# A change to a kernel

A Trainium2 kernel in raw Bass. Each change is traced through the code before it is run; then its result is given, and at the end why.

## The inputs

From the reference program:

~~~python
kernel_name = 'mk_decoder_preln_d1_seqx_r4_866df9'
~~~

The reference program's inputs, by name, type and shape:

~~~text
x: float32 [16, 256, 256]
ctx_1024: float32 [16, 256, 256]
L0_attn_ln1_w: float32 [256]
L0_attn_Wq: float32 [256, 256]
L0_attn_Wk: float32 [256, 256]
L0_attn_Wv: float32 [256, 256]
L0_attn_rel_bias: float32 [32, 16]
L0_attn_scale: float32 [16]
L0_attn_Wo: float32 [256, 256]
L0_attn_ln2_w: float32 [256]
L0_attn_W1: float32 [256, 1024]
L0_attn_W2: float32 [1024, 256]
L0_xattn_Wq: float32 [256, 256]
L0_xattn_Wk: float32 [256, 256]
L0_xattn_Wv: float32 [256, 256]
L0_xattn_Wo: float32 [256, 256]
L0_xattn_lambda_param: float32 []
L0_xattn_ln1_g: float32 [256]
L0_xattn_ln1_b: float32 [256]
L0_xattn_ln2_g: float32 [256]
L0_xattn_ln2_b: float32 [256]
L0_xattn_ffn_w1: float32 [256, 1024]
L0_xattn_ffn_b1: float32 [1024]
L0_xattn_ffn_w2: float32 [1024, 256]
L0_xattn_ffn_b2: float32 [256]
L0_ffn_scale: float32 [256]
L0_ffn_centroids: float32 [8, 256]
L0_ffn_up_w: float32 [8, 256, 1024]
L0_ffn_down_w: float32 [8, 512, 256]
~~~

## The kernel

This version passes the check below. Parts that the changes do not touch are left out, as marked.

~~~python
from contextlib import ExitStack
import numpy as np
import concourse.bass as bass
import concourse.mybir as mybir
F32 = mybir.dt.float32
F32R = mybir.dt.float32r
F16 = mybir.dt.float16
BF16 = mybir.dt.bfloat16
I32 = mybir.dt.int32
U32 = mybir.dt.uint32
ALU = mybir.AluOpType
ACT = mybir.ActivationFunctionType
AX_X = mybir.AxisListType.X
P = 128
B, S, D = 16, 256, 256
T = S // P
C = D // P
H0, D0 = 16, 16
H1, D1 = 8, 32
HID = 1024
J = HID // P
E = 8
EH = 512
EJ = EH // P
BUCKETS = 32
NT = B * T
TILES_MAX = NT + E - 1
SHARED = 23040
QUARTERS = 4
ROUTE_IN_TILE = 25
ROUTE_EXPERTS = ROUTE_IN_TILE + QUARTERS + 3
ROUTE_ALL = ROUTE_EXPERTS + 6
RN_STEPS = 15
SCOLS = S + P + 1
GROUP = 4
TOP_BANKS = (3, 7)
COPIES = P // H0
NPA, NPB = 8, 6
def a_s(*heads):
    return ("score", "A", heads)
def b_s(*heads):
    return ("score", "B", heads)
PLAN = [a_s(0, 1), a_s(2, 3), ("lengths", "C", 0), ("out", "D", 0), ("out", "D", 1), ("rows", "C", 0)]
# ... lines 44 to 49 left out
    def add(banks, jobs):
        out.extend((job, banks[n % len(banks)]) for n, job in enumerate(jobs))
# ... lines 52 to 75 left out
UNSIGNALLED = ("A.o0", "A.o1", "B.o0", "B.o1")
BANKS, BANK_OF = {}, {}
# ... lines 78 to 80 left out
SPLIT = ("w11", "w01", "w02",)
SPLIT_FROM = 3
PHASES = [(0, 1, "P"), (1, 1, "PA"), (2, 1, "PAB"), (3, 1, "PABD"), (4, B - 4, "PABDC"), (B, 1, "ABDC"),
          (B + 1, 1, "BDC"), (B + 2, 1, "DC"), (B + 3, 1, "C")]
class Turn:
    def __init__(self, phase, k):
        self.first, self.count, self.stages = PHASES[phase]
        self.phase, self.k = phase, k
    def batch(self, stage):
        return self.k + (self.first - "PABDC".index(stage))
    def _before(self, job, counted):
        bank = [j for j in BANKS[BANK_OF[job]] if counted(j)]
        before = sum(n * sum(j[0] in st for j in bank) for _, n, st in PHASES[:self.phase])
        mine = [j for j in bank if j[0] in self.stages]
        return self.k * len(mine) + (before + mine.index(job))
    def used(self, job):
        return self._before(job, lambda j: True)
    def signalled(self, job):
        return self._before(job, lambda j: j not in UNSIGNALLED)
def build(nc, d):
    ctx = ExitStack()
    with ctx:
        _build(nc, d, ctx)
def _build(nc, d, ctx):
    def sem(name):
        return ctx.enter_context(nc.semaphore(name))
    def sbuf(stack, name, shape, dt=F32):
        return stack.enter_context(nc.sbuf_tensor(name, shape, dt))
    LONE = (mybir.EngineType.Pool, mybir.EngineType.SP)
    s_passed = {e: sem(f"waits_passed_{n}") for n, e in enumerate(LONE + (mybir.EngineType.DVE,))}
    def wait(eng, s, value, lone=False):
        if isinstance(value, int):
            if value > 0:
                eng.wait_ge(s, value)
            return
        eng.wait_ge(s, value)
        if lone or eng.engine in LONE:
            eng.sem_inc(s_passed[eng.engine], 1)
    toep = nc.dram_tensor("toep", (H0, P, 3 * P), F32, kind="Internal")
    rows_x = nc.dram_tensor("rows_x", (B * S, D), F32, kind="Internal")
    rows_skip = nc.dram_tensor("rows_skip", (B * S, D), F32, kind="Internal")
    hi_of = {name: nc.dram_tensor(f"rounded_{name}", (P, C * HID), F32, kind="Internal") for name in SPLIT}
    low_of = {name: nc.dram_tensor(f"low_{name}", (P, C * HID), F32, kind="Internal") for name in SPLIT}
    bank = [ctx.enter_context(nc.psum_tensor(f"bank{n}", [P, 512], F32)) for n in range(8)]
    bank_full = [sem(f"bank_full{n}") for n in range(8)]
    bank_free = [sem(f"bank_free{n}") for n in range(8)]
    def claim(pe, turn, job):
        wait(pe, bank_free[BANK_OF[job]], turn.used(job))
        return bank[BANK_OF[job]]
    def full(eng, turn, job):
        wait(eng, bank_full[BANK_OF[job]], turn.signalled(job) + 1)
        return bank[BANK_OF[job]]
    def taken(eng, turn, job, lone=False):
        wait(eng, bank_free[BANK_OF[job]], turn.used(job) + 1, lone)
    def f_sem(job):
        return bank_full[BANK_OF[job]]
    def e_sem(job):
        return bank_free[BANK_OF[job]]
    ident = sbuf(ctx, "ident", [P, P])
# ... lines 140 to 167 left out
        at = [first]
        def carve(name, shape, dt=F32):
            n = int(np.prod(shape[1:]))
            place[name] = at[0]
            words = n if dt not in (F16, BF16) else n // 2
            start = at[0]
            at[0] += -(-words // 8) * 8
            assert at[0] <= SHARED, f"{name} finds no room"
            view = shared[0:shape[0], start:start + words]
            if dt != F32:
                view = view.bitcast(dt)
            dims = "abcd"[:len(shape) - 1]
            return view.rearrange(f"p ({' '.join(dims)}) -> p {' '.join(dims)}", **dict(zip(dims, shape[1:])))
# ... lines 181 to 234 left out
    def doubles(stack, sizes, wanted):
        made, at = {}, 0
        for name, words in sizes:
            if name not in wanted:
                sbuf(stack, f"under_{name}", [P, words])
                continue
            alias, shape = wanted[name]
            made[alias] = sbuf(stack, alias, shape, F32R)
            if words > C * HID and name != "made0":
                sbuf(stack, f"above_{name}", [P, words - int(np.prod(shape[1:]))])
        return made
# ... lines 246 to 258 left out
    def in_a(name, shape, dt=F32):
        words = int(np.prod(shape[1:])) // (2 if dt == F16 else 1)
        in_pa.append((name, words))
        return sbuf(pa, name, shape, dt)
# ... lines 263 to 293 left out
    def flat(ap):
        return ap.rearrange("p a b -> p (a b)")
# ... lines 296 to 305 left out
    PER_BATCH = {
# ... lines 307 to 316 left out
    def after(eng, name, batch, n=None, lone=False):
        per = PER_BATCH[name]
        wait(eng, sig[name], batch * per + (per if n is None else n), lone)
# ... lines 320 to 322 left out
    def bc(ap, n):
        return ap.unsqueeze(len(ap.shape)).to_broadcast(list(ap.shape) + [n])
    def over_t(ap):
        return ap.unsqueeze(1).to_broadcast([P, T, D])
    def tok(t):
        return slice(t * P, (t + 1) * P)
    block = ctx.enter_context(nc.Block())
    ctx.enter_context(nc.allow_non_contiguous_dma(reason="a few vectors laid over partitions, once"))
    def w_view(ap):
        return ap.rearrange("(c p) n -> p c n", p=P)
    def on_all(ap):
        return ap.rearrange("(o n) -> o n", o=1).to_broadcast([P, ap.shape[0]])
    bias_loads = [(onehot, d["bucket_onehot"]), (relb[:], d["L0_attn_rel_bias"])]
# ... lines 336 to 359 left out
    BIAS_LOADED, ALL_LOADED, QK_LOADED, V_LOADED, A_LOADED, LATER_LOADED = (
        16 * len(loads) for loads in (bias_loads, setup_loads, qk_loads, v_loads, a_loads, later_loads))
    CONSTS = 9
# ... lines 363 to 365 left out
    def of_batch(tiles, b):
        one = tiles[b:b + 1] if isinstance(b, int) else tiles[bass.ds(b, 1)]
        return one.rearrange("o p t n -> (o p) t n")
    def each(eng, body, skip=0):
        for phase, (_, count, _) in list(enumerate(PHASES))[skip:]:
            if count == 1:
                body(Turn(phase, 0))
            else:
                with eng.Fori(0, count) as k:
                    body(Turn(phase, k))
# ... lines 376 to 394 left out
    down = sbuf(ctx, "down", [P, E, EJ, D])
    m_xhi = sbuf(ctx, "m_xhi", [P, 2, C, P], F32R)
    m_xlow = sbuf(ctx, "m_xlow", [P, 2, C, P], F32R)
    UP_HI_END = E * C * 2 * EH - 5 * C * S
# ... lines 399 to 401 left out
    m_row = moe("m_row", [P, 2, 2, 1], U32)
    m_token = moe("m_token", [P, 2, 1], U32)
    m_in = moe("m_in", [P, 2, D])
    m_skip = moe("m_skip", [P, 2, D])
    m_sg = moe("m_sg", [P, 2, EH])
    m_h = moe("m_h", [P, 2, EH])
    m_hT = moe("m_hT", [P, 2, EJ, P])
    m_out = moe("m_out", [P, 2, D])
# ... lines 410 to 434 left out
    BY_TILE = {"m_loaded": 16, "m_skip": 16, "m_row": 1, "m_x": 1, "m_xT": 1, "m_xl": 1, "m_up": 1, "m_silu": 1,
               "m_h": 1, "m_ht": 1, "m_hT": 1, "m_down": 1, "m_out": 1, "m_stored": 16}
    mig = [{name: sem(f"{name}{u}") for name in BY_TILE} for u in range(2)]
    def after_tile(eng, name, k, u, n=1):
        wait(eng, mig[u][name], (k + n) * BY_TILE[name])
    def phase1_over(eng):
        after(eng, "c_expert", B - 1)
        after(eng, "c_rows", B - 1)
        after(eng, "c_stored", B - 1)
    PAIRS = (TILES_MAX - 1) // 2
    H_BANK, DOWN_BANK = (6, 2), (7, 4)
    def tile_steps(eng, body):
        body(0, 2, 2, 2)
        with eng.Fori(0, PAIRS - 3) as k:
            body(k + 1, 2, 2, 2)
        body(PAIRS - 2, 2, 2, TILES_MAX - 2 * PAIRS)
        body(PAIRS - 1, 2, TILES_MAX - 2 * PAIRS, 0)
        if TILES_MAX > 2 * PAIRS:
            body(PAIRS, 1, 0, 0)
    @block.sync
    def _(sp):
        for dst, src in bias_loads:
            sp.dma_start(dst, src).then_inc(s_bias, 16)
        sp.dma_start(x_in[:], of_batch(x_tiles, 0)).then_inc(sig["a_loaded"], 16)
        for dst, src in setup_loads:
            sp.dma_start(dst, src).then_inc(s_setup_dma, 16)
        for dst, src in qk_loads:
            sp.dma_start(dst, src).then_inc(s_qk, 16)
# ... lines 463 to 475 left out
        def load_experts():
            after(sp, "b_xl", B - 1)
            for e in range(E):
                sp.dma_start(up[:, e], w_view(d["L0_ffn_up_w"][e])).then_inc(s_up[e], 16)
                sp.dma_start(down[:, e], w_view(d["L0_ffn_down_w"][e])).then_inc(s_wmoe, 16)
        def turn(it):
            if it.first == B + 1:
                load_experts()
            if it.first == SPLIT_FROM:
# ... lines 485 to 487 left out
                for name in SPLIT:
                    sp.dma_start(flat(weight_hi[name][:]).bitcast(F32), hi_of[name].ap()).then_inc(s_round[name], 16)
            if "P" in it.stages and it.first > 0:
                b = it.batch("P")
# ... lines 492 to 498 left out
            if it.first == SPLIT_FROM - 1:
                for n, name in enumerate(SPLIT):
                    sp.wait_ge(s_hi, n + 1)
                    sp.dma_start(hi_of[name].ap(), made_low[n % 2].bitcast(F32)).then_inc(s_hi_out[name], 16)
                    sp.wait_ge(s_low, n + 1)
                    sp.dma_start(low_of[name].ap(), made_low[n % 2].bitcast(F32)).then_inc(s_low_out[name], 16)
            if "A" in it.stages and it.first >= SPLIT_FROM:
                full(sp, it, f"A.s{H0 - 1}")
                sp.dma_start(flat(w01_low[:]).bitcast(F32), low_of["w01"].ap()).then_inc(s_low_in["w01"], 16)
                after(sp, "a_p_used", it.batch("A"))
                sp.dma_start(flat(w02_low[:]).bitcast(F32), low_of["w02"].ap()).then_inc(s_low_in["w02"], 16)
            if "B" in it.stages:
                after(sp, "b_p_used", it.batch("B"))
                if it.first == SPLIT_FROM - 1:
                    sp.wait_ge(s_low_out["w11"], 16)
                sp.dma_start(flat(w11_low[:]).bitcast(F32), low_of["w11"].ap()).then_inc(s_low_in["w11"], 16)
            if "C" in it.stages:
                b = it.batch("C")
# ... lines 517 to 521 left out
    def _(act):
        copy = nc.scalar.copy
# ... lines 524 to 527 left out
        def copy_tops(rounds):
            for n in rounds:
                act.wait_ge(s_top_full, n + 1)
                pair = bias_max[n // 4][:, 2 * (n % 4):2 * (n % 4) + 2]
                copy(pair, bank[TOP_BANKS[n % 2]][:].rearrange("p (h s) -> p h s", s=S)).then_inc(s_top, 1)
        copy_tops(range(4))
        def bias_exp():
            for q in range(H0 // GROUP):
                act.wait_ge(s_eb, 2 * q + 2)
                part = eb[:, GROUP * q:GROUP * q + GROUP, 0:S + P]
                nc.scalar.activation(part, part, ACT.Exp).then_inc(s_exp, 1)
        def round_aside(which):
            for n in which:
                if n == 0:
                    act.wait_ge(s_w, 4 * C + 3)
                if n == 2:
                    act.wait_ge(s_low_out[SPLIT[0]], 16)
                copy(made_low[n % 2], flat(weight[SPLIT[n]][:])).then_inc(s_hi, 1)
        def round_up_weights(which):
            for e in which:
                act.wait_ge(s_up[e], 16)
                copy(flat(up_hi[:, e]), flat(up[:, e])).then_inc(s_up_hi, 1)
        def evacuate(it, job, dst, view=None):
            src = full(act, it, job)[:]
            copy(dst, src if view is None else view(src)).then_inc(e_sem(job), 1)
        def turn(it):
            A, Bb, Dd, Cc = (st in it.stages for st in "ABDC")
            a, b, dd, c = (it.batch(st) for st in "ABDC")
            def scaled_rows():
                after(act, "c_norms", c)
                for t in range(T):
                    after(act, "c_xs", c, t + 1)
                    nc.scalar.activation(c_rows[:, t, 0:D], c_rows[:, t, 0:D], ACT.Copy, scale=c_sc[:, 6, t:t + 1]
                                         ).then_inc(sig["c_rows"], 1)
# ... lines 562 to 565 left out
            if Dd:
                copy(flat(d_qT_hi[:]), full(act, it, "D.q")[:]).then_inc(sig["d_qhi"], 1)
            if it.first == B + 2:
                after(act, "x1_kept", B - 1)
# ... lines 570 to 577 left out
            def high(job, dst):
                ps = full(act, it, job)
                copy(dst[:].rearrange("p c s -> p (c s)"), ps[:]).then_inc(sig["b_hi"], 1)
# ... lines 581 to 583 left out
            def hidden(n):
                ps = full(act, it, f"D.h{n}")
                nc.scalar.activation(b_hT[:, 2 * n], ps[:, 0:S], ACT.Relu, bias=b11[:, 2 * n:2 * n + 1])
                nc.scalar.activation(b_hT[:, 2 * n + 1], ps[:, S:], ACT.Relu,
                                     bias=b11[:, 2 * n + 1:2 * n + 2]).then_inc(e_sem(f"D.h{n}"), 1)
# ... lines 589 to 611 left out
            if A:
                if not isinstance(a, int) or a > 0:
                    after(act, "b_mv", a - 1)
                copy(x_keep[:], x_in[:]).then_inc(sig["a_kept"], 1)
                if it.first == 1:
                    bias_exp()
# ... lines 618 to 655 left out
            if Bb:
                if Dd:
                    after(act, "x1_kept2", dd)
                copy(x1_keep[:], x1[:]).then_inc(sig["x1_kept"], 1)
            if Cc:
                for t in range(T):
# ... lines 662 to 670 left out
            if A and it.first >= SPLIT_FROM:
                copy(flat(a_zT_hi[:]), full(act, it, "A.z")[:]).then_inc(sig["a_zhi"], 1)
            elif A:
                evacuate(it, "A.z", a_xnT[:].rearrange("p c s -> p (c s)"))
            if A:
# ... lines 676 to 679 left out
                for n in range(4):
                    ps = full(act, it, f"A.h{n}")
                    dst = flat(a_hT[:, 2 * n:2 * n + 2])
                    if it.first >= SPLIT_FROM:
                        nc.scalar.activation(flat(a_hT_hi[:, 2 * n:2 * n + 2]), ps[:], ACT.Relu).then_inc(sig["a_hhi"], 1)
                    else:
                        nc.scalar.activation(dst, ps[:], ACT.Relu).then_inc(e_sem(f"A.h{n}"), 1)
# ... lines 687 to 692 left out
                for t in range(T):
                    nc.scalar.activation(a_xl[:, t], x_in[:, t], ACT.Identity, scale=a_sc[:, 1, t:t + 1],
                                         bias=a_sc[:, 7, t:t + 1]).then_inc(sig["a_xl"], 1)
        each(act, turn)
        act.wait_ge(s_iota, 8)
        act.wait_ge(s_route, ROUTE_IN_TILE)
        nc.scalar.activation(number[:, :, 1], in_tile[:], ACT.Copy, scale=io_p[:, 0:1]).then_inc(s_numbered, 1)
        def transposed(k, u):
            after_tile(act, "m_x", k, u)
            copy(flat(m_xhi[:, u]), bank[u][:, 0:C * P]).then_inc(mig[u]["m_xT"], 1)
        def step(k, n, nxt, nxt2):
            for u in range(n):
                after_tile(act, "m_up", k, u)
                nc.scalar.activation(m_sg[:, u], bank[3 + 2 * u][:], ACT.Silu).then_inc(mig[u]["m_silu"], 1)
                after_tile(act, "m_ht", k, u)
                copy(m_hT[:, u].rearrange("p j s -> p (j s)"), bank[H_BANK[u]][:]).then_inc(mig[u]["m_hT"], 1)
            for u in range(nxt):
                transposed(k + 1, u)
        transposed(0, 0)
        transposed(0, 1)
        tile_steps(act, step)
    @block.gpsimd
    def _(pool):
        done = [0]
        def const(ins):
            ins.then_inc(s_const, 1)
            done[0] += 1
# ... lines 720 to 744 left out
        def power(out, in_, name):
            pool.tensor_tensor(out, in_, mhalf[:, 0:out.shape[-1]], ALU.pow).then_inc(sig[name], 1)
# ... lines 747 to 771 left out
        def layer(mv, rs, name, batch, eps):
            pool.tensor_scalar(rs[:, 0], mv[:, :, 1], eps, None, ALU.add).then_inc(sig[name], 1)
            after(pool, name, batch, 1)
            power(rs[:, 1], rs[:, 0], name)
# ... lines 776 to 826 left out
        for io, pattern, base, by_partition in (
                (io_e, [[1, E]], 0, 0), (io_t, [[P, NT]], 0, 0), (io_i, [[1, TILES_MAX]], 0, 0), (io_n, [[1, NT]], 0, 0),
                (io_r, [[1, P]], 0, 0), (io_p, [[1, 1]], 1, 1)):
            pool.iota(io[:], pattern=pattern, base=base, channel_multiplier=by_partition,
                      allow_small_or_imprecise_dtypes=True).then_inc(s_iota, 1)
        pool.memset(ones_nt[:], 1.0).then_inc(s_iota, 1)
        pool.affine_select(out=tri[:], in_=ones[:], compare_op=ALU.is_gt, fill=0.0, base=0, pattern=[[1, P]],
# ... lines 834 to 836 left out
        pool.tensor_tensor(number[:, :, 0], in_tile[:], io_n[:].unsqueeze(2).to_broadcast([P, NT, TILES_MAX]),
                           ALU.mult).then_inc(s_numbered, 1)
        def gather(dst, src, rows, name, u):
            pool.indirect_dma_start(out=dst[:, u], out_offset=None, in_=src.ap(),
                                    in_offset=bass.IndirectOffsetOnAxis(ap=rows, axis=0)
                                    ).then_inc(mig[u][name], 16)
        pool.wait_ge(s_route, ROUTE_ALL)
        for u in range(2):
            gather(m_in, rows_x, sorted_row[:, u:u + 1], "m_loaded", u)
        for u in range(2):
            gather(m_skip, rows_skip, sorted_row[:, u:u + 1], "m_skip", u)
        for u in range(2):
            after_tile(pool, "m_x", 0, u)
            gather(m_in, rows_x, sorted_row[:, 2 + u:3 + u], "m_loaded", u)
        def step(k, n, nxt, nxt2):
            for u in range(nxt2):
                after_tile(pool, "m_x", k + 1, u)
                after_tile(pool, "m_row", k, u)
                gather(m_in, rows_x, m_row[:, 0, u], "m_loaded", u)
            for u in range(n):
                after_tile(pool, "m_out", k, u)
                pool.indirect_dma_start(
                    out=d["out"], out_offset=bass.IndirectOffsetOnAxis(ap=m_token[:, u], axis=0),
                    in_=m_out[:, u], in_offset=None, bounds_check=B * S - 1, oob_is_err=False,
                ).then_inc(mig[u]["m_stored"], 16)
                if u < nxt:
                    gather(m_skip, rows_skip, m_row[:, 1, u], "m_skip", u)
        tile_steps(pool, step)
        for u in range(2):
            pool.wait_ge(mig[u]["m_stored"], 16 * ((TILES_MAX + 1 - u) // 2))
    @block.vector
    def _(dve):
        tt, ts = dve.tensor_tensor, dve.tensor_scalar
        def scale_rows(w, n, loaded, value):
            dve.wait_ge(loaded, value)
            for c in range(C):
                ts(w[:, c], w[:, c], ln0[:, n, c:c + 1], None, ALU.mult).then_inc(s_w, 1)
        def scale_b_weights():
            dve.wait_ge(s_later, LATER_LOADED)
            ts(w1q[:], w1q[:], float(D1) ** -0.5, None, ALU.mult).then_inc(s_w, 1)
            dve.wait_ge(s_lam, 4)
            ts(w1o[:], w1o[:], lam[:, 0:1], None, ALU.mult).then_inc(s_w, 1)
        def fold_gain():
            dve.wait_ge(s_fold, 1)
            tt(b11[:], bank[0][:, 0:J], b11[:], ALU.add).then_inc(s_w, 1)
            for c in range(C):
                ts(w11[:, c], w11[:, c], gain1[:, 0, c:c + 1], None, ALU.mult).then_inc(s_w, 1)
        def subtract_maxima():
            for q in range(H0 // GROUP):
                if q % 2 == 0:
                    dve.wait_ge((s_tp, s_tp2)[q // 2], 16 * T)
                dve.wait_ge(s_top, 2 * q + 2)
                heads = slice(GROUP * q, GROUP * q + GROUP)
                top = bias_max[q // 2][:, GROUP * (q % 2):GROUP * (q % 2) + GROUP]
                tt(eb[:, heads, S:S + P], eb[:, heads, P:S], top[:, :, 0:P], ALU.subtract).then_inc(s_eb, 1)
                dve.wait_ge(s_eb, 2 * q + 1)
                tt(eb[:, heads, 0:S], eb[:, heads, 0:S], top, ALU.subtract).then_inc(s_eb, 1)
        def low_parts(which):
            for n in which:
                dve.wait_ge(s_hi, n + 1)
                dve.wait_ge(s_hi_out[SPLIT[n]], 16)
                tt(made_low[n % 2], flat(weight[SPLIT[n]][:]), made_low[n % 2].bitcast(F32), ALU.subtract).then_inc(s_low, 1)
        def rest_of_up(halves):
            for n in halves:
                e, c_ = n // C, n % C
                if c_ == 0:
                    dve.wait_ge(s_up_hi, e + 1)
                ins = tt(up_low[:, e, c_], up[:, e, c_], up_hi[:, e, c_].bitcast(F32), ALU.subtract)
            ins.then_inc(s_up_low, len(halves) // C)
        def rest(it, job, dst, hi, name, n=None):
            ps = full(dve, it, job)
            first = SPLIT_FROM - 1 if name[0] == "a" else 0
            wait(dve, sig[name], (it.batch("D" if name == "d_qhi" else "A") - first) * PER_BATCH[name] + (n or 1))
            if n:
                ins = dve.scalar_tensor_tensor(flat(dst), ps[:], 0.0, flat(hi).bitcast(F32), ALU.max, ALU.subtract)
            else:
                ins = tt(flat(dst), ps[:], flat(hi).bitcast(F32), ALU.subtract)
            ins.then_inc(e_sem(job), 1)
        def rest_of_hidden(it, which):
            for n in which:
                part = slice(2 * n, 2 * n + 2)
                rest(it, f"A.h{n}", a_hT_low[:, part], a_hT_hi[:, part], "a_hhi", n + 1)
        def stats(x, st, mv, s_stats, s_mv, batch):
            for t in range(T):
                dve.bn_stats(st[:, t], x[:, t]).then_inc(sig[s_stats], 1)
            for t in range(T):
                after(dve, s_stats, batch, t + 1, lone=True)
                dve.bn_aggr(mv[:, t], st[:, t]).then_inc(sig[s_mv], 1)
        def shifted(out, x, mv, scale, name):
            for t in range(T):
                ts(out[:, t], x[:, t], mv[:, t, 0:1], scale[:, t:t + 1], ALU.subtract,
                   ALU.mult).then_inc(sig[name], 1)
# ... lines 929 to 954 left out
        def turn(it):
            A, Bb, Dd, Cc = (st in it.stages for st in "ABDC")
            a, b, dd, c = (it.batch(st) for st in "ABDC")
            def nearest():
                after(dve, "c_nx", c)
                for t in range(T):
                    ts(c_tmp[:, t], cnorm[:], c_nx[:, t:t + 1], None, ALU.add).then_inc(sig["c_tmp"], 1)
                after(dve, "c_tmp", c)
                ps = full(dve, it, "C.dist")
                tt(c_nd[:], ps[:, 0:T * E].rearrange("p (t e) -> p t e", e=E), c_tmp[:],
                   ALU.subtract).then_inc(e_sem("C.dist"), 1)
                taken(dve, it, "C.dist", lone=True)
                for t in range(T):
# ... lines 968 to 974 left out
            def low(job, n, lo, hi):
                after(dve, "b_hi", b, n)
                tt(lo[:].rearrange("p c s -> p (c s)"), bank[BANK_OF[job]][:],
                   hi[:].bitcast(F32).rearrange("p c s -> p (c s)"), ALU.subtract).then_inc(e_sem(job), 1)
            def inverse_lengths(a, between):
                x, xh, y, u, w = (a_nw[:, n] for n in range(5))
                step = [0]
                def link(ins, ready=True):
                    ins.then_inc(sig["a_rn"], 1)
                    step[0] += 1
                    if ready:
                        after(dve, "a_rn", a, step[0])
# ... lines 987 to 1009 left out
            def low_k():
                if Bb:
                    low("B.k", 1, b_kl, b_kh)
# ... lines 1013 to 1016 left out
            def heads(t):
                ps = bank[BANK_OF[f"A.qk{t}"]]
                tt(a_hat[:, t].rearrange("p (h d) -> p h d", d=D0), ps[:].rearrange("p (h d) -> p h d", d=D0),
                   bc(a_rn[:, t], D0), ALU.mult).then_inc(e_sem(f"A.qk{t}"), 1)
# ... lines 1021 to 1027 left out
            def maxima(jobs):
                for n in jobs if Bb else ():
                    ps = full(dve, it, f"B.m{n}")
                    dve.tensor_reduce(b_nm[:, n // 4, :, n % 4, 0:1], ps[:].rearrange("p (m s) -> p m s", s=S), AX_X,
                                      ALU.max, negate=True).then_inc(e_sem(f"B.m{n}"), 1)
# ... lines 1033 to 1160 left out
        dve.wait_ge(s_lam, 1)
        ts(lam[:, 1:2], lam[:, 1:2], 1.0, None, ALU.add).then_inc(s_lam, 1)
        dve.wait_ge(s_lam, 2)
        dve.reciprocal(lam[:, 2:3], lam[:, 1:2]).then_inc(s_lam, 1)
        dve.wait_ge(s_lam, 3)
        ts(lam[:, 0:1], lam[:, 2:3], -1.0, 1.0, ALU.mult, ALU.add).then_inc(s_lam, 1)
        dve.wait_ge(s_pe_setup, 2)
        ts(cent_t[:].rearrange("p c e -> p (c e)"), bank[1][:, 0:C * E], 2.0, None, ALU.mult).then_inc(s_cent, 1)
        dve.wait_ge(s_cent, 1)
        tt(cent_sq[:], cent_t[:], cent_t[:], ALU.mult).then_inc(s_cent, 1)
        dve.wait_ge(s_pe_setup, 3)
        ts(cnorm[:], bank[2][:, 0:E], 0.25, None, ALU.mult).then_inc(s_cent, 1)
        dve.wait_ge(s_cent, 3)
        dve.wait_ge(s_sc, 2)
        dve.wait_ge(s_qk, QK_LOADED)
        for c in range(C):
            ts(w0qk[:, c], w0qk[:, c], ln0[:, 0, c:c + 1], None, ALU.mult).then_inc(s_w, 1)
        scale_rows(w0v, 0, s_v, V_LOADED)
        dve.wait_ge(s_const, CONSTS)
# ... lines 1180 to 1184 left out
        def chain(ins):
            ins.then_inc(s_route, 1)
            link[0] += 1
            dve.wait_ge(s_route, link[0])
        def over(ap, n, m):
            return ap.unsqueeze(1).to_broadcast([P, n, m])
        chain(tt(oh[:], bc(expert_of[:], E), over(io_e[:], NT, E), ALU.is_equal))
# ... lines 1192 to 1225 left out
        chain(ts(r_id[:, 1], found[:, 0], float(P), -1.0, ALU.mult, ALU.add))
        chain(tt(r_id[:, 2], r_id[:, 0], found[:, 1], ALU.add))
        chain(tt(r_id[:, 2], r_id[:, 2], r_id[:, 1], ALU.add))
        chain(ts(r_id[:, 3], r_id[:, 2], float(B * S - 1), None, ALU.min))
        chain(dve.tensor_copy(sorted_row[:], r_id[:, 3]))
        assert link[0] == ROUTE_ALL
        rest_of_up(range(12, 16))
        def rest_of_rows(k, u):
            after_tile(dve, "m_xT", k, u)
            tt(flat(m_xlow[:, u]), bank[u][:, 0:C * P], flat(m_xhi[:, u]).bitcast(F32), ALU.subtract
               ).then_inc(mig[u]["m_xl"], 1)
        for u in range(2):
            rest_of_rows(0, u)
        def of_tile(which, i):
            return r_id[:, which, i:i + 1] if isinstance(i, int) else r_id[:, which, bass.ds(i, 1)]
        def step(k, n, nxt, nxt2):
            for u in range(n):
                after_tile(dve, "m_silu", k, u)
                tt(m_h[:, u], bank[2 + 2 * u][:], m_sg[:, u], ALU.mult).then_inc(mig[u]["m_h"], 1)
            for u in range(nxt2):
                after_tile(dve, "m_loaded", k + 1, u)
                ts(m_row[:, 0, u], of_tile(3, 2 * k + 4 + u), 1.0, None, ALU.mult).then_inc(mig[u]["m_row"], 1)
            for u in range(n):
                after_tile(dve, "m_stored", k, u, 0)
                ts(m_token[:, u], of_tile(2, 2 * k + u), 1.0, None, ALU.mult)
                after_tile(dve, "m_down", k, u)
                after_tile(dve, "m_skip", k, u)
                if u < nxt:
                    ts(m_row[:, 1, u], of_tile(3, 2 * k + 2 + u), 1.0, None, ALU.mult)
                tt(m_out[:, u], bank[DOWN_BANK[u]][:, 0:D], m_skip[:, u], ALU.add).then_inc(mig[u]["m_out"], 1)
                if u == 0:
                    for v in range(nxt):
                        rest_of_rows(k + 1, v)
        tile_steps(dve, step)
    @block.tensor
    def _(pe):
        mm = nc.tensor.matmul
        def product(out, lhsT, rhs, first=True, last=True, **kw):
            return mm(out, lhsT=lhsT, rhs=rhs, start=first, stop=last, **kw)
        pe.wait_ge(s_relb, 1)
        product(bank[0][:, 0:S], relb_rows.rearrange("b h g -> b (h g)"), onehot).then_inc(s_pe_setup, 1)
        pe.wait_ge(s_setup_dma, ALL_LOADED)
        pe.wait_ge(s_const, CONSTS)
# ... lines 1269 to 1275 left out
        def spread_tops(rounds):
            for n in rounds:
                if n >= 2:
                    pe.wait_ge(s_top, n - 1)
                for h in (2 * n, 2 * n + 1):
                    row = ident[:, COPIES * h:COPIES * h + 1].to_broadcast([P, P])
                    ins = product(bank[TOP_BANKS[n % 2]][:, h % 2 * S:h % 2 * S + S], row, top_rows)
                ins.then_inc(s_top_full, 1)
# ... lines 1284 to 1287 left out
        def transposes(it, job, x):
            ps = claim(pe, it, job)
            for c in range(C):
                for t in range(T):
                    ins = nc.tensor.transpose(ps[:, c * S + t * P:c * S + (t + 1) * P], x[:, t, c * P:(c + 1) * P],
                                              ident[:])
            ins.then_inc(f_sem(job), 1)
        def rows_out(it, job, xT, w, of_tile=tok):
            ps = claim(pe, it, job)
            for t in range(T):
                for c in range(C):
                    ins = product(ps[:, t * D:(t + 1) * D], xT[:, c, of_tile(t)], w[:, c, :], c == 0, c == C - 1)
            ins.then_inc(f_sem(job), 1)
        def cols_out(it, job, xT, w, first_chunk):
            ps = claim(pe, it, job)
            for m in range(2):
                for c in range(C):
                    at = (first_chunk + m) * P
                    ins = product(ps[:, m * S:(m + 1) * S], w[:, c, at:at + P], xT[:, c, :], c == 0, c == C - 1)
            ins.then_inc(f_sem(job), 1)
# ... lines 1308 to 1321 left out
        def scores_a(it, heads):
            rows = {n: slice(64 * (n % 2), 64 * (n % 2) + 64) for n in heads}
            ps = {n: claim(pe, it, f"A.s{n}") for n in heads}
            for n in heads:
                product(ps[n][:, 0:S], a_kT[rows[n], n // 2, 0:P], a_qT[rows[n], n // 2, :])
            for n in heads:
                product(ps[n][:, S:SCOLS], a_kT[rows[n], n // 2, P:], a_qT[rows[n], n // 2, 0:SCOLS - S]
                        ).then_inc(f_sem(f"A.s{n}"), 1)
# ... lines 1330 to 1412 left out
            def rough(jobs):
                ps = {n: claim(pe, it, f"B.m{n}") for n in jobs}
                for m in range(C):
                    for n in jobs:
                        r = 32 * (n % 4)
                        ins = product(ps[n][:, m * S:(m + 1) * S], b_qh[r:r + 32, m, tok(n // 4)],
                                      b_kh[r:r + 32, m, :])
                        if m == C - 1:
                            ins.then_inc(f_sem(f"B.m{n}"), 1)
# ... lines 1422 to 1459 left out
            def out_eighth(n):
                if n == 0:
                    claim(pe, it, "D.out")
                t, ps = n // 4, bank[BANK_OF["D.out"]]
                for j in range(2 * (n % 4), 2 * (n % 4) + 2):
                    if t == 0 and j % 2 == 0:
                        taken(pe, it, f"D.h{j // 2}")
                    ins = product(ps[:, t * D:(t + 1) * D], b_hT[:, j, tok(t)], w12[:, j, :], j == 0, j == J - 1)
                if n == 7:
                    ins.then_inc(f_sem("D.out"), 1)
# ... lines 1470 to 1553 left out
        flat = oh[:].rearrange("p n e -> p (n e)")
        product(bank[0][:, 0:NT * E], tri[:], flat)
        product(bank[1][:, 0:NT * E], ones[:], flat).then_inc(s_pp, 1)
        pe.wait_ge(s_numbered, 2)
        for n in range(NT):
            if n % (NT // QUARTERS) == 0:
                pe.wait_ge(s_route, ROUTE_IN_TILE + 1 + n // (NT // QUARTERS))
            ins = product(bank[2][:, 0:2 * TILES_MAX], in_row[:, n], number[:, n].rearrange("p w i -> p (w i)"),
                          n == 0, n == NT - 1)
        ins.then_inc(s_pp, 1)
        pe.wait_ge(s_route, ROUTE_ALL)
        pe.wait_ge(s_wmoe, 16 * E)
        pe.wait_ge(s_up_low, E)
        def transpose_in(k, u):
            after_tile(pe, "m_loaded", k, u)
            after_tile(pe, "m_xl", k, u, 0)
            for c in range(C):
                ins = nc.tensor.transpose(bank[u][:, c * P:(c + 1) * P], m_in[:, u, c * P:(c + 1) * P], ident[:])
            ins.then_inc(mig[u]["m_x"], 1)
        transpose_in(0, 0)
        transpose_in(0, 1)
        def step(k, n, nxt, nxt2):
            expert = []
            for u in range(n):
                i = 2 * k + u
                at = tile_expert[0:1, i:i + 1] if isinstance(i, int) else tile_expert[0:1, bass.ds(i, 1)]
                expert.append(pe.value_load(at, min_val=0, max_val=E - 1))
            def up_half(u, half, x_low_new):
                for x, w_part in ((m_xhi, up_hi), (m_xhi, up_low), (m_xlow, up_hi)):
                    if x is m_xlow and x_low_new:
                        after_tile(pe, "m_xl", k, u)
                    for c in range(C):
                        w = w_part[:, bass.ds(expert[u], 1), c, half * EH:(half + 1) * EH]
                        ins = product(bank[2 + 2 * u + half][:], x[:, u, c], w.rearrange("p o n -> p (o n)"),
                                      c == 0 and x is m_xhi and w_part is up_hi, c == C - 1 and x is m_xlow)
                return ins
            def turn_hidden(u):
                after_tile(pe, "m_h", k, u)
                if u == 0:
                    after_tile(pe, "m_hT", k, 0, 0)
                for j in range(EJ):
                    ins = nc.tensor.transpose(bank[H_BANK[u]][:, j * P:(j + 1) * P], m_h[:, u, j * P:(j + 1) * P],
                                              ident[:])
                ins.then_inc(mig[u]["m_ht"], 1)
            def down_tile(u):
                after_tile(pe, "m_hT", k, u)
                if u == 0:
                    after_tile(pe, "m_out", k, 0, 0)
                for j in range(EJ):
                    w = down[:, bass.ds(expert[u], 1), j, :]
                    ins = product(bank[DOWN_BANK[u]][:, 0:D], m_hT[:, u, j], w.rearrange("p o n -> p (o n)"), j == 0,
                                  j == EJ - 1)
                ins.then_inc(mig[u]["m_down"], 1)
            after_tile(pe, "m_xT", k, 0)
            after_tile(pe, "m_h", k, 0, 0)
            after_tile(pe, "m_hT", k, 1, 0)
            up_half(0, 0, True)
            up_half(0, 1, False).then_inc(mig[0]["m_up"], 1)
            if n == 2:
                after_tile(pe, "m_xT", k, 1)
                after_tile(pe, "m_h", k, 1, 0)
                after_tile(pe, "m_out", k, 1, 0)
                up_half(1, 1, True)
            turn_hidden(0)
            if n == 2:
                up_half(1, 0, False).then_inc(mig[1]["m_up"], 1)
            down_tile(0)
            if n == 2:
                turn_hidden(1)
            for u in range(nxt):
                transpose_in(k + 1, u)
            if n == 2:
                down_tile(1)
        tile_steps(pe, step)
_INS = ["x", "ctx_1024", "L0_attn_ln1_w", "L0_attn_Wq", "L0_attn_Wk", "L0_attn_Wv", "L0_attn_rel_bias",
        "L0_attn_scale", "L0_attn_Wo", "L0_attn_ln2_w", "L0_attn_W1", "L0_attn_W2", "L0_xattn_Wq", "L0_xattn_Wk",
        "L0_xattn_Wv", "L0_xattn_Wo", "L0_xattn_lambda_param", "L0_xattn_ln1_g", "L0_xattn_ln1_b",
        "L0_xattn_ln2_g", "L0_xattn_ln2_b", "L0_xattn_ffn_w1", "L0_xattn_ffn_b1", "L0_xattn_ffn_w2",
        "L0_xattn_ffn_b2", "L0_ffn_scale", "L0_ffn_centroids", "L0_ffn_up_w", "L0_ffn_down_w"]
def bucket_onehot():
    dist = np.arange(S)
    exact = BUCKETS // 2
    safe = np.maximum(dist, 1).astype(np.float32)
    ratio = np.log(safe / np.float32(exact)) / np.float32(np.log(128 / exact)) * np.float32(BUCKETS - exact)
    bucket = np.where(dist < exact, dist, np.minimum(exact + ratio.astype(np.int32), BUCKETS - 1))
    return (np.arange(BUCKETS)[:, None] == bucket[None, :]).astype(np.float32)
def kernel(**inputs):
# ... lines 1641 to 1644 left out
    for name in _INS:
# ... lines 1646 to 1649 left out
        d[name] = nc.dram_tensor(f"in_{name}", a.shape, mybir.dt.from_np(a.dtype), kind="ExternalInput").ap()
    a = bucket_onehot()
    arrays["in_bucket_onehot"] = a
    d["bucket_onehot"] = nc.dram_tensor("in_bucket_onehot", a.shape, F32, kind="ExternalInput").ap()
    d["out"] = nc.dram_tensor("out_rows", (B * S, D), F32, kind="ExternalOutput").ap()
# ... lines 1655 to 1658 left out
~~~

## The check

Each version is built for the chip and then run in the instruction-level simulator with its race detector on. The run must end, and the outputs must be finite and agree with the reference within bounds. A version can fail by a data race, a semaphore race, a deadlock, NaN or inf, wrong values, a read of memory that it has not written, or a refusal by the build. The simulator fills memory that was never written with NaN and refuses most reads of bytes that still belong to an earlier tile. The race detector takes semaphore waits and drains, with what follows from them, as order. Queue order serves between TensorE's matmuls and transposes, except in the row-tile case below; on another engine it does not order a compute instruction's write after an earlier compute instruction's read, whatever the distance. It also counts as data races, when nothing orders them, two engines on one PSUM bank and 32-partition quadrant, reads included; two matmuls from different row tiles of one tiling mode into one bank and quadrant; and two Pool instructions in which different Q7 cores both read or both write the same 16 partitions, the cores being counted from each operand's start partition. A wait on an engine's compute instruction covers its earlier compute instructions. Most reads of SBUF or PSUM bytes last written under another tensor's name are refused, padding included.

## Change 1, to the kernel above

~~~diff
--- before.py
+++ after.py
@@ -441,16 +441,21 @@
         after(eng, "c_expert", B - 1)
         after(eng, "c_rows", B - 1)
         after(eng, "c_stored", B - 1)
-    PAIRS = (TILES_MAX - 1) // 2
-    H_BANK, DOWN_BANK = (6, 2), (7, 4)
+    PAIRS = TILES_MAX // 2
+    H_BANK = (6, 1)
+    assert TILES_MAX == 2 * PAIRS + 1
+    def x_bank(u):
+        return bank[0][:, u * C * P:(u + 1) * C * P]
+    def down_bank(u):
+        return bank[7][:, u * D:(u + 1) * D]
     def tile_steps(eng, body):
         body(0, 2, 2, 2)
-        with eng.Fori(0, PAIRS - 3) as k:
-            body(k + 1, 2, 2, 2)
-        body(PAIRS - 2, 2, 2, TILES_MAX - 2 * PAIRS)
-        body(PAIRS - 1, 2, TILES_MAX - 2 * PAIRS, 0)
-        if TILES_MAX > 2 * PAIRS:
-            body(PAIRS, 1, 0, 0)
+        body(1, 2, 2, 2)
+        with eng.Fori(0, PAIRS - 4) as k:
+            body(k + 2, 2, 2, 2)
+        body(PAIRS - 2, 2, 2, 1)
+        body(PAIRS - 1, 2, 1, 0)
+        body(PAIRS, 1, 0, 0)
     @block.sync
     def _(sp):
         for dst, src in bias_loads:
@@ -699,15 +704,16 @@
         nc.scalar.activation(number[:, :, 1], in_tile[:], ACT.Copy, scale=io_p[:, 0:1]).then_inc(s_numbered, 1)
         def transposed(k, u):
             after_tile(act, "m_x", k, u)
-            copy(flat(m_xhi[:, u]), bank[u][:, 0:C * P]).then_inc(mig[u]["m_xT"], 1)
+            copy(flat(m_xhi[:, u]), x_bank(u)).then_inc(mig[u]["m_xT"], 1)
         def step(k, n, nxt, nxt2):
-            for u in range(n):
-                after_tile(act, "m_up", k, u)
-                nc.scalar.activation(m_sg[:, u], bank[3 + 2 * u][:], ACT.Silu).then_inc(mig[u]["m_silu"], 1)
-                after_tile(act, "m_ht", k, u)
-                copy(m_hT[:, u].rearrange("p j s -> p (j s)"), bank[H_BANK[u]][:]).then_inc(mig[u]["m_hT"], 1)
-            for u in range(nxt):
-                transposed(k + 1, u)
+            for u in range(2):
+                if u < n:
+                    after_tile(act, "m_up", k, u)
+                    nc.scalar.activation(m_sg[:, u], bank[3 + 2 * u][:], ACT.Silu).then_inc(mig[u]["m_silu"], 1)
+                    after_tile(act, "m_ht", k, u)
+                    copy(m_hT[:, u].rearrange("p j s -> p (j s)"), bank[H_BANK[u]][:]).then_inc(mig[u]["m_hT"], 1)
+                if u < nxt:
+                    transposed(k + 1, u)
         transposed(0, 0)
         transposed(0, 1)
         tile_steps(act, step)
@@ -848,19 +854,26 @@
         for u in range(2):
             after_tile(pool, "m_x", 0, u)
             gather(m_in, rows_x, sorted_row[:, 2 + u:3 + u], "m_loaded", u)
+        def store(k, u, n, more):
+            after_tile(pool, "m_out", k, u, n)
+            pool.indirect_dma_start(
+                out=d["out"], out_offset=bass.IndirectOffsetOnAxis(ap=m_token[:, u], axis=0),
+                in_=m_out[:, u], in_offset=None, bounds_check=B * S - 1, oob_is_err=False,
+            ).then_inc(mig[u]["m_stored"], 16)
+            if more:
+                gather(m_skip, rows_skip, m_row[:, 1, u], "m_skip", u)
+        def next_rows(k, u):
+            after_tile(pool, "m_x", k + 1, u)
+            after_tile(pool, "m_row", k, u)
+            gather(m_in, rows_x, m_row[:, 0, u], "m_loaded", u)
         def step(k, n, nxt, nxt2):
-            for u in range(nxt2):
-                after_tile(pool, "m_x", k + 1, u)
-                after_tile(pool, "m_row", k, u)
-                gather(m_in, rows_x, m_row[:, 0, u], "m_loaded", u)
-            for u in range(n):
-                after_tile(pool, "m_out", k, u)
-                pool.indirect_dma_start(
-                    out=d["out"], out_offset=bass.IndirectOffsetOnAxis(ap=m_token[:, u], axis=0),
-                    in_=m_out[:, u], in_offset=None, bounds_check=B * S - 1, oob_is_err=False,
-                ).then_inc(mig[u]["m_stored"], 16)
-                if u < nxt:
-                    gather(m_skip, rows_skip, m_row[:, 1, u], "m_skip", u)
+            if not isinstance(k, int) or k > 0:
+                store(k, 1, 0, n == 2)
+            if nxt2 > 0:
+                next_rows(k, 0)
+            store(k, 0, 1, nxt > 0)
+            if nxt2 > 1:
+                next_rows(k, 1)
         tile_steps(pool, step)
         for u in range(2):
             pool.wait_ge(mig[u]["m_stored"], 16 * ((TILES_MAX + 1 - u) // 2))
@@ -1232,30 +1245,41 @@
         rest_of_up(range(12, 16))
         def rest_of_rows(k, u):
             after_tile(dve, "m_xT", k, u)
-            tt(flat(m_xlow[:, u]), bank[u][:, 0:C * P], flat(m_xhi[:, u]).bitcast(F32), ALU.subtract
+            tt(flat(m_xlow[:, u]), x_bank(u), flat(m_xhi[:, u]).bitcast(F32), ALU.subtract
                ).then_inc(mig[u]["m_xl"], 1)
         for u in range(2):
             rest_of_rows(0, u)
         def of_tile(which, i):
             return r_id[:, which, i:i + 1] if isinstance(i, int) else r_id[:, which, bass.ds(i, 1)]
+        def next_row(k, u):
+            after_tile(dve, "m_loaded", k + 1, u)
+            ts(m_row[:, 0, u], of_tile(3, 2 * k + 4 + u), 1.0, None, ALU.mult).then_inc(mig[u]["m_row"], 1)
+        def hidden_tile(k, u):
+            after_tile(dve, "m_silu", k, u)
+            tt(m_h[:, u], bank[2 + 2 * u][:], m_sg[:, u], ALU.mult).then_inc(mig[u]["m_h"], 1)
+        def sum_out(k, u, back, more):
+            after_tile(dve, "m_stored", k, u, -back)
+            ts(m_token[:, u], of_tile(2, 2 * k + u - 2 * back), 1.0, None, ALU.mult)
+            after_tile(dve, "m_down", k, u, 1 - back)
+            after_tile(dve, "m_skip", k, u, 1 - back)
+            if more:
+                ts(m_row[:, 1, u], of_tile(3, 2 * k + 2 + u - 2 * back), 1.0, None, ALU.mult)
+            tt(m_out[:, u], down_bank(u), m_skip[:, u], ALU.add).then_inc(mig[u]["m_out"], 1)
         def step(k, n, nxt, nxt2):
-            for u in range(n):
-                after_tile(dve, "m_silu", k, u)
-                tt(m_h[:, u], bank[2 + 2 * u][:], m_sg[:, u], ALU.mult).then_inc(mig[u]["m_h"], 1)
-            for u in range(nxt2):
-                after_tile(dve, "m_loaded", k + 1, u)
-                ts(m_row[:, 0, u], of_tile(3, 2 * k + 4 + u), 1.0, None, ALU.mult).then_inc(mig[u]["m_row"], 1)
-            for u in range(n):
-                after_tile(dve, "m_stored", k, u, 0)
-                ts(m_token[:, u], of_tile(2, 2 * k + u), 1.0, None, ALU.mult)
-                after_tile(dve, "m_down", k, u)
-                after_tile(dve, "m_skip", k, u)
-                if u < nxt:
-                    ts(m_row[:, 1, u], of_tile(3, 2 * k + 2 + u), 1.0, None, ALU.mult)
-                tt(m_out[:, u], bank[DOWN_BANK[u]][:, 0:D], m_skip[:, u], ALU.add).then_inc(mig[u]["m_out"], 1)
-                if u == 0:
-                    for v in range(nxt):
-                        rest_of_rows(k + 1, v)
+            hidden_tile(k, 0)
+            if nxt2 > 0:
+                next_row(k, 0)
+            if not isinstance(k, int) or k > 0:
+                sum_out(k, 1, 1, n == 2)
+            if nxt > 0:
+                rest_of_rows(k + 1, 0)
+            if n == 2:
+                hidden_tile(k, 1)
+            if nxt2 > 1:
+                next_row(k, 1)
+            sum_out(k, 0, 0, nxt > 0)
+            if nxt > 1:
+                rest_of_rows(k + 1, 1)
         tile_steps(dve, step)
     @block.tensor
     def _(pe):
@@ -1566,18 +1590,17 @@
         pe.wait_ge(s_up_low, E)
         def transpose_in(k, u):
             after_tile(pe, "m_loaded", k, u)
-            after_tile(pe, "m_xl", k, u, 0)
+            after_tile(pe, "m_xl", k, 1 - u, u)
             for c in range(C):
-                ins = nc.tensor.transpose(bank[u][:, c * P:(c + 1) * P], m_in[:, u, c * P:(c + 1) * P], ident[:])
+                ins = nc.tensor.transpose(x_bank(u)[:, c * P:(c + 1) * P], m_in[:, u, c * P:(c + 1) * P], ident[:])
             ins.then_inc(mig[u]["m_x"], 1)
         transpose_in(0, 0)
         transpose_in(0, 1)
         def step(k, n, nxt, nxt2):
-            expert = []
-            for u in range(n):
-                i = 2 * k + u
+            expert = {}
+            def choose(u, i):
                 at = tile_expert[0:1, i:i + 1] if isinstance(i, int) else tile_expert[0:1, bass.ds(i, 1)]
-                expert.append(pe.value_load(at, min_val=0, max_val=E - 1))
+                expert[u] = pe.value_load(at, min_val=0, max_val=E - 1)
             def up_half(u, half, x_low_new):
                 for x, w_part in ((m_xhi, up_hi), (m_xhi, up_low), (m_xlow, up_hi)):
                     if x is m_xlow and x_low_new:
@@ -1587,43 +1610,44 @@
                         ins = product(bank[2 + 2 * u + half][:], x[:, u, c], w.rearrange("p o n -> p (o n)"),
                                       c == 0 and x is m_xhi and w_part is up_hi, c == C - 1 and x is m_xlow)
                 return ins
+            def up_tile(u):
+                after_tile(pe, "m_xT", k, u)
+                after_tile(pe, "m_h", k, u, 0)
+                up_half(u, 1, True)
+                up_half(u, 0, False).then_inc(mig[u]["m_up"], 1)
             def turn_hidden(u):
                 after_tile(pe, "m_h", k, u)
-                if u == 0:
-                    after_tile(pe, "m_hT", k, 0, 0)
+                after_tile(pe, "m_hT", k, u, 0)
                 for j in range(EJ):
                     ins = nc.tensor.transpose(bank[H_BANK[u]][:, j * P:(j + 1) * P], m_h[:, u, j * P:(j + 1) * P],
                                               ident[:])
                 ins.then_inc(mig[u]["m_ht"], 1)
-            def down_tile(u):
-                after_tile(pe, "m_hT", k, u)
-                if u == 0:
-                    after_tile(pe, "m_out", k, 0, 0)
+            def down_tile(u, back):
+                after_tile(pe, "m_hT", k, u, 1 - back)
+                after_tile(pe, "m_out", k, 1 - u, 0)
                 for j in range(EJ):
-                    w = down[:, bass.ds(expert[u], 1), j, :]
-                    ins = product(bank[DOWN_BANK[u]][:, 0:D], m_hT[:, u, j], w.rearrange("p o n -> p (o n)"), j == 0,
-                                  j == EJ - 1)
+                    w = down[:, bass.ds(expert[u - 2 * back], 1), j, :]
+                    ins = product(down_bank(u), m_hT[:, u, j], w.rearrange("p o n -> p (o n)"), j == 0, j == EJ - 1)
                 ins.then_inc(mig[u]["m_down"], 1)
-            after_tile(pe, "m_xT", k, 0)
-            after_tile(pe, "m_h", k, 0, 0)
-            after_tile(pe, "m_hT", k, 1, 0)
-            up_half(0, 0, True)
-            up_half(0, 1, False).then_inc(mig[0]["m_up"], 1)
+            further = not isinstance(k, int) or k > 0
+            choose(0, 2 * k)
+            if further:
+                choose(-1, 2 * k - 1)
+            up_tile(0)
+            if further:
+                down_tile(1, 1)
             if n == 2:
-                after_tile(pe, "m_xT", k, 1)
-                after_tile(pe, "m_h", k, 1, 0)
-                after_tile(pe, "m_out", k, 1, 0)
-                up_half(1, 1, True)
+                choose(1, 2 * k + 1)
             turn_hidden(0)
+            if nxt > 0:
+                transpose_in(k + 1, 0)
             if n == 2:
-                up_half(1, 0, False).then_inc(mig[1]["m_up"], 1)
-            down_tile(0)
+                up_tile(1)
+            down_tile(0, 0)
             if n == 2:
                 turn_hidden(1)
-            for u in range(nxt):
-                transpose_in(k + 1, u)
-            if n == 2:
-                down_tile(1)
+            if nxt > 1:
+                transpose_in(k + 1, 1)
         tile_steps(pe, step)
 _INS = ["x", "ctx_1024", "L0_attn_ln1_w", "L0_attn_Wq", "L0_attn_Wk", "L0_attn_Wv", "L0_attn_rel_bias",
         "L0_attn_scale", "L0_attn_Wo", "L0_attn_ln2_w", "L0_attn_W1", "L0_attn_W2", "L0_xattn_Wq", "L0_xattn_Wk",
~~~

### Trace

1. Hunks in order.
 - Geometry: `PAIRS = TILES_MAX // 2`, `H_BANK = (6, 1)`; `x_bank(u)` is bank 0 columns 256u to 256u+255; `down_bank(u)` is the same split of bank 7. Step 1 is peeled from the loop.
 - ACT: `transposed(k + 1, u)` moves inside the u loop.
 - Pool: `store` and `next_rows`; the u=1 store moves one step later.
 - DVE: `next_row`, `hidden_tile` and `sum_out` with `back`, reordered.
 - PE: `transpose_in` waits on the other slot's `m_xl`; `choose`, `up_tile`, `down_tile(u, back)`; `down_tile(1, 1)` belongs to the previous step.

2. Trip counts. NT = 32, so TILES_MAX = 39 and PAIRS = 19; the assert holds with 39 = 2·19+1. The bodies run k = 0, 1, then `Fori(0, 15)` gives 2..16, then 17 (2,2,1), 18 (2,1,0), 19 (1,0,0). Slot 0 therefore gets 20 tiles and slot 1 gets 19. Rows requested by `next_row(k, u)` are 2k+4+u: (16,1) gives 37 and (17,0) gives 38, the last tile. Nothing is skipped or doubled.

3. Can bank 0 collide, now that both slots share it? `after_tile(pe, "m_xl", k, 1 - u, u)` makes slot 0 of tile k wait for `m_xl1 >= k`, and slot 1 wait for `m_xl0 >= k+1`. DVE's `m_xl` follows `m_xT`, which follows `m_x`. The bank thus goes PE(0,0), ACT, DVE, PE(0,1), ACT, DVE, PE(1,0). At k=0, slot 0 waits for 0 and slot 1 for 1, which `rest_of_rows(0, 0)` supplies. At k=19, `m_xl1 >= 19` is met by step 17's `rest_of_rows(18, 1)`. One accessor at a time.

4. Bank 7. `down_tile` waits `after_tile(pe, "m_out", k, 1 - u, 0)`. The down of (k−1,1) in step k waits `m_out0 >= k`, meaning (k−1,0) has been read; the down of (k,0) then waits `m_out1 >= k`, meaning (k−1,1) has been read. For k=1 the first is 1, supplied by step 0's `sum_out(0, 0, 0, ...)`. On accumulation, the Trainium skill's page on PSUM says `first_mm` clears bits over the whole bank, so two open groups would destroy each other. Here each group's four matmuls are issued contiguously and close before the other half's group begins, and cleared bits leave finished data intact.

5. Other banks. Slot 0's up product uses 2 and 3, slot 1's uses 4 and 5. `up_tile` waits `m_h[u] >= k`; that DVE multiply follows `m_silu`, so both banks have been read. The hidden transposes use 6 and 1 and both wait `m_hT[u] >= k`. Bank 1's earlier route counts and bank 0's are before `pe.wait_ge(s_route, ROUTE_ALL)`. The reading lines of the route are left out, but the chain through `ROUTE_ALL` precedes. Bank 4 no longer carries a down result, so the dropped wait on `m_out` before slot 1's up product has nothing to protect.

6. Buffers written again.
 - `m_xhi[u]` for k+1 is copied after `m_x(k+1,u)`, which PE issues after `up_tile(u)` of k; that up waited for `m_xl(k,u)`, so DVE's read is past too.
 - `m_hT1` for k is written after `m_ht(k,1)`, issued after the delayed `down_tile(1, 1)` of k−1 in the same step. The signal covers that earlier PE read.
 - `m_h[u]` for k follows `m_up(k,u)`, issued after `turn_hidden` of k−1. `m_sg` follows `m_up`, which waited on `m_h`.
 - `m_in[u]` is gathered for k+2 only after `m_x[u] >= k+2`.

7. Delayed output indices. `sum_out(k, 1, 1, ...)` uses token 2k−1, tile (k−1,1), and skip row 2k+1, tile (k,1). It waits `m_stored1 >= 16(k−1)`, `m_down1 >= k`, `m_skip1 >= 16k`. At k=1 these are 0, 1, 16, and the initial gather gives the 16. At k=10: 144, 10, 160. At k=19: 288, 19, 304, with `more` false, as tile 39 does not exist. Pool's `store(k, 1, 0, n == 2)` waits `m_out1 >= k`, then gathers the skip for (k,1). The final waits are 320 and 304, matching 20 and 19 stores.

8. Small index buffers and DMA semaphores. `m_token[u]` and `m_out[u]` are rewritten after the previous store's full count. `m_row[:, 1, u]` is rewritten after the `m_skip` count of the gather that read it; `m_row[:, 0, u]` after `m_loaded(k+1,u)`. The writes without an increment are covered by the later `m_out`. Is more than one DMA in flight on a semaphore? A next store follows an `m_out` that waited for the former; a next load follows an `m_x` that waited for the former; a next skip follows the `m_out` that used the former. Each semaphore has one transfer outstanding.

9. Is there a wait cycle? PE step k: up(k,0), down(k−1,1), turn(k,0), x(k+1,0), up(k,1), down(k,0), turn(k,1), x(k+1,1).
 - turn(k,0) needs DVE `hidden_tile(k,0)`, first in its step, after `rest_of_rows(k,1)`, whose transpose ended PE's step k−1.
 - x(k+1,0) needs the row load from Pool's step k−1. That comes after store (k−2,1), whose sum used PE's down in step k−1.
 - down(k,0) needs `sum_out` of (k−1,1), which needs down(k−1,1), earlier on PE, and `next_row(k, 0)`'s load, also from Pool's step k−1.
 - turn(k,1) needs `hidden_tile(k, 1)`, behind `rest_of_rows(k+1, 0)`; its transpose is already issued, and ACT copies it before `Silu` of (k,1).
 - x(k+1,1) needs Pool's `next_rows(k-1, 1)`, behind store (k−1,0), whose sum ended DVE's step k−1.
 Every edge goes backwards, in step 19 too, where n=1 removes the work of tile (19,1) on all engines.

10. Build matters. `expert[u - 2 * back]` is key −1 for the delayed down and 0 otherwise; both are chosen before use, and key 1 before `up_tile(1)`. `choose(-1, 2 * k - 1)` starts at 1. PE's `flat` is shadowed by a tensor view, but the changed PE code does not call it. There are more value loads, 16 printed loads against 9; the Trainium skill does not say the limit on registers, and no printed line shows one exceeded. Slices are 256 fp32 columns inside one bank.

11. Weighing. No printed place leaves an access unordered or an index off. The riskiest new access is the shared bank 0, closed by `after_tile(pe, "m_xl", k, 1 - u, u)`; next is bank 7, closed by `after_tile(pe, "m_out", k, 1 - u, 0)`. Register use on PE is the remaining doubt. The forecast is a pass.

Verdict before the run: it passes the check (chance of passing: 88 in 100).

### Result

The version passed the check. It also gave the right result on a Trainium2 chip.

## Why change 1 passed

A near version failed with a data race:

~~~text
PsumBankConflict: PSUM bank conflict (core 0): Activation READ(bank0) and the earlier PE WRITE(bank0) both use PSUM bank 0, partitions 0-31, and nothing orders them: the earlier instruction is PE instruction #6795 and engine Activation is only synchronized with PE instructions through #6793.
Prior Instruction I-6518 :  PE Matmult out=[dt.float32@bank0_set+384:[[512, 128], [1, 128]]] in=[dt.float32@ident_set:[[128, 128], [1, 128]], dt.float32@shared_set+14384:[[23040, 128], [1, 128]]] start_tensor_calc=True stop_tensor_calc=True is_transpose=True tile_size=(128, 128) tile_position=(0, 0)  update:S[m_x1]++1
[cut]
~~~

From that version to this one:

~~~diff
--- before.py
+++ after.py
@@ -1591,5 +1591,5 @@
         def transpose_in(k, u):
             after_tile(pe, "m_loaded", k, u)
-            after_tile(pe, "m_xl", k, u, 0)
+            after_tile(pe, "m_xl", k, 1 - u, u)
             for c in range(C):
                 ins = nc.tensor.transpose(x_bank(u)[:, c * P:(c + 1) * P], m_in[:, u, c * P:(c + 1) * P], ident[:])
@@ -1625,5 +1625,5 @@
             def down_tile(u, back):
                 after_tile(pe, "m_hT", k, u, 1 - back)
-                after_tile(pe, "m_out", k, u, -back)
+                after_tile(pe, "m_out", k, 1 - u, 0)
                 for j in range(EJ):
                     w = down[:, bass.ds(expert[u - 2 * back], 1), j, :]
~~~

Packing both slots' transposed inputs into bank 0, and both down results into bank 7, is the most fragile place. The rule, stated by the check and by the Trainium skill's page on PSUM, is that two engines on one bank and quadrant need an order even when their columns differ.

For bank 0 the line is `after_tile(pe, "m_xl", k, 1 - u, u)`. Slot 1 of tile k waits for `m_xl0 >= k+1`, and slot 0 for `m_xl1 >= k`. DVE raises `m_xl` after reading the bank, and it waited on `m_xT`, so ACT's copy is over too.

The near version waited on its own slot, `after_tile(pe, "m_xl", k, u, 0)`. At k = 0 that is no wait, so between `transpose_in(0, 0)` and `transpose_in(0, 1)` PE waits only for slot 1's `m_loaded`. Its message shows this kind of pair: a PE transpose into bank 0 at +384 that updates `m_x1`, against an ACT read of bank 0 synchronized only through #6793, before #6795. The ACT read is likely slot 0's copy, `transposed(0, 0)`; its operand is cut from the message.

Bank 7 is guarded by `after_tile(pe, "m_out", k, 1 - u, 0)`. The near version had `-back` on its own slot there; that hunk's failure alone is not run.

The trace in hindsight. The forecast was right. Step 3 decided it, with step 4 doing the same for bank 7; the near version's message fits step 3's pair of slots.

Step 10's count, "16 printed loads against 9", holds. The new `step` body makes two loads for slots 0 and -1 and one for slot 1. Bodies traced are k = 0, 1, the loop, 17, 18 and 19: 2 + 3 + 3 + 3 + 3 + 2 = 16. The old code, with 39 tiles, had `PAIRS` = 19 and bodies 0, loop, 17, 18, 19: 2 + 2 + 2 + 2 + 1 = 9. Step 9 is wrong in one detail: the sum of (k−1,0) does not end DVE's step k−1, because `rest_of_rows(k, 1)` follows it there; the edge still goes backwards, so its conclusion stands.

Step 5 leaned on left-out route lines for banks 0 and 1. The build settles the doubt about registers.

To carry over. When a change packs two slots' results into one PSUM bank, check that each PE write waits for the other slot's last reader on every engine, from the first tile on, since disjoint columns do not help.
